# A change to a kernel

A Trainium2 kernel in raw Bass. Each change is traced through the code before it is run; then its result is given, and at the end why.

## The inputs

From the reference program:

~~~python
kernel_name = 'mk_xattn_ffn_d2_seqx_r4_8f49d8'
~~~

The reference program's inputs, by name, type and shape:

~~~text
x: float32 [8, 256, 256]
ctx_768: float32 [8, 256, 192]
mask_BxS_bf1: bool [8, 256]
mask_BxS2_bf1: bool [8, 256]
L0_xattn_Wq: float32 [256, 128]
L0_xattn_Wk: float32 [192, 128]
L0_xattn_Wv: float32 [192, 256]
L0_xattn_W_film_in: float32 [256, 512]
L0_xattn_b_film_in: float32 [512]
L0_xattn_W_film_out: float32 [256, 512]
L0_xattn_b_film_out: float32 [512]
L0_xattn_g_norm_in: float32 [256]
L0_xattn_b_norm_in: float32 [256]
L0_xattn_g_norm_out: float32 [256]
L0_xattn_b_norm_out: float32 [256]
L0_xattn_g_ffn: float32 [256]
L0_xattn_b_ffn: float32 [256]
L0_xattn_W1: float32 [256, 1024]
L0_xattn_b1: float32 [1024]
L0_xattn_W2: float32 [1024, 256]
L0_xattn_b2: float32 [256]
L0_xattn_log_dt: float32 [256]
L0_xattn_A_re: float32 [256, 64]
L0_xattn_A_im: float32 [256, 64]
L0_xattn_C_re: float32 [256, 64]
L0_xattn_C_im: float32 [256, 64]
L0_xattn_D_skip: float32 [256]
L0_xattn_mod_gate: float32 []
L0_ffn_q_nw: float32 [255, 256]
L0_ffn_q_nb: float32 [255]
L0_ffn_q_w1: float32 [256, 256, 16]
L0_ffn_q_b1: float32 [256, 16]
L0_ffn_q_w2: float32 [256, 16, 256]
L0_ffn_q_b2: float32 [256, 256]
L0_ffn_k_nw: float32 [255, 256]
L0_ffn_k_nb: float32 [255]
L0_ffn_k_w1: float32 [256, 256, 16]
L0_ffn_k_b1: float32 [256, 16]
L0_ffn_k_w2: float32 [256, 16, 256]
L0_ffn_k_b2: float32 [256, 256]
L0_ffn_v_nw: float32 [255, 256]
L0_ffn_v_nb: float32 [255]
L0_ffn_v_w1: float32 [256, 256, 16]
L0_ffn_v_b1: float32 [256, 16]
L0_ffn_v_w2: float32 [256, 16, 256]
L0_ffn_v_b2: float32 [256, 256]
L0_ffn_f_nw: float32 [255, 256]
L0_ffn_f_nb: float32 [255]
L0_ffn_f_w1: float32 [256, 256, 16]
L0_ffn_f_b1: float32 [256, 16]
L0_ffn_f_w2: float32 [256, 16, 256]
L0_ffn_f_b2: float32 [256, 256]
L1_xattn_wq: float32 [256, 256]
L1_xattn_bq: float32 [256]
L1_xattn_wk: float32 [192, 256]
L1_xattn_bk: float32 [256]
L1_xattn_wv: float32 [192, 256]
L1_xattn_bv: float32 [256]
L1_xattn_wo: float32 [256, 256]
L1_xattn_bo: float32 [256]
L1_ffn_router_w: float32 [256, 8]
L1_ffn_router_bias: float32 []
L1_ffn_gate_w: float32 [8, 256, 128]
L1_ffn_up_w: float32 [8, 256, 128]
L1_ffn_down_w: float32 [8, 128, 256]
L1_ffn_s_gate_w: float32 [256, 512]
L1_ffn_s_up_w: float32 [256, 512]
L1_ffn_s_down_w: float32 [512, 256]
~~~

## The kernel

This version passes the check below. Parts that the changes do not touch are left out, as marked.

~~~python
from contextlib import ExitStack
import numpy as np
import concourse.bass as bass
from concourse import mybir
ALU = mybir.AluOpType
ACT = mybir.ActivationFunctionType
AX_X = mybir.AxisListType.X
F32 = mybir.dt.float32
BF16 = mybir.dt.bfloat16
I32 = mybir.dt.int32
U8 = mybir.dt.uint8
P = 128
B = 8
S = 256
D = 256
# ... lines 16 to 18 left out
DC = D // P
NT = B * ST
H0, DH0, TOPK = 4, 32, 32
HID = 4 * D
HC = HID // P
# ... lines 24 to 28 left out
NN, NL, LW, DEPTH = 255, 256, 16, 8
# ... lines 30 to 40 left out
GL = 16
NG = NL // GL
GH = GL * LW
# ... lines 44 to 72 left out
    def __init__(self, eng, handle, turn=0, per=0):
# ... lines 74 to 78 left out
    def wait(self, n=None):
# ... lines 80 to 87 left out
class Core:
    def __init__(self, nc, ctx, dram):
        self.nc, self.ctx, self.dram, self.own = nc, ctx, dram, []
# ... lines 91 to 104 left out
    def sb(self, ctx, name, shape, dt=F32, side="left"):
        return ctx.enter_context(self.nc.sbuf_tensor(name, shape, dt, side=side))
# ... lines 107 to 110 left out
        for part, n in zip(parts, sizes):
# ... lines 112 to 121 left out
    def ps(self, ctx, name, shape, dt=F32):
        return ctx.enter_context(self.nc.psum_tensor(name, shape, dt))
# ... lines 124 to 129 left out
    def phase(self, stage, *args, **kwargs):
        self.own = []
        stage(self, *args, **kwargs)
        self.nc.clear_and_free_semaphores(self.own)
# ... lines 134 to 143 left out
class FirstWeights:
    LOADS, LATE = 16, 7
    def __init__(self, core, ctx):
        self.dram = core.dram
        def sb(name, shape, dt=F32):
            return core.sb(ctx, "a_" + name, shape, dt)
# ... lines 150 to 159 left out
        w1, b1 = sb("w1", [P, DC, HID]), sb("b1", [P, HC])
        w2 = sb("w2", [P, HC, D])
# ... lines 162 to 199 left out
def first_stage(core, ctx, kr, ki, weights, leaves, tokens):
    nc, dram = core.nc, core.dram
    R = H0 * ST
    HALF = R // 2
    HD = D // 2
    with ExitStack() as own:
        def sb(name, shape, dt=F32):
            return core.sb(own, name, shape, dt)
# ... lines 208 to 219 left out
        turn = sb("s4_turned_spectrum", [P, 2, D])
# ... lines 221 to 226 left out
        part = [part0, part1]
# ... lines 228 to 284 left out
        y_first, y_sb, y_ps = sig("a_y_first"), sig("a_y"), sig("a_y_ps")
        xt_pre, xt_sb = sig("a_xt_pre"), sig("a_xt")
        h_var, h_rs, h_sb = sig("a_h_var"), sig("a_h_rstd"), sig("a_h")
# ... lines 288 to 302 left out
        with nc.Block() as block:
# ... lines 304 to 331 left out
            def _(pool):
# ... lines 333 to 356 left out
                def film_gains():
# ... lines 358 to 369 left out
                    for n, at, add in ((0, 0, g_in), (0, D, b_in)):
                        here = film[n][unit, 0, at:at + D]
                        pool.tensor_tensor(here, here, add[unit], ALU.add).then_inc(film_set, 1)
                    here = film[1][unit, 0, 0:D]
                    pool.tensor_scalar(here, here, 1.0, None, ALU.add).then_inc(film_set, 1)
# ... lines 375 to 401 left out
                def block_products(m):
                    x, y, part = ([t[:, n].rearrange("p (j d) -> p j d", j=2) for n in range(k)]
                                  for t, k in ((spec, 2), (yspec, 2), (prod, 4)))
                    own = [t[:, 0:1].to_broadcast([P, 2, D]) for t in (kr, ki)]
# ... lines 406 to 413 left out
                    pool.tensor_tensor(y[1], part[2], part[3], ALU.add).then_inc(y_first.s, 1)
# ... lines 415 to 422 left out
                    pool.tensor_tensor(y[1][:, 1], y[1][:, 1], part[2][:, 0], ALU.add
                                       ).then_inc(y_sb.s, 1)
# ... lines 425 to 491 left out
            def _(act):
# ... lines 493 to 564 left out
                def projected(f):
                    reached(act, proj_ps, f)
                    released(act, score_ps, f)
                    own = slice(0, 2 if f < 2 else 1)
                    act.activation(qk[:, own], pB[:, own], ACT.Copy).then_inc(proj_sb.s, 1)
# ... lines 570 to 594 left out
                def step(i):
# ... lines 596 to 604 left out
                    if has(e):
# ... lines 606 to 610 left out
                        last.then_inc(h_sb.s, 1)
# ... lines 612 to 692 left out
                for t, ps in ((kr, pC), (ki, pH)):
                    act.activation(t[:], ps[:], ACT.Copy, scale=2.0).then_inc(spectrum_in, 1)
# ... lines 695 to 960 left out
            def _(pe):
# ... lines 962 to 1084 left out
                def step(i):
# ... lines 1086 to 1163 left out
                    if has(m):
# ... lines 1165 to 1176 left out
                        last.then_inc(y_ps.s, 1)
# ... lines 1178 to 1194 left out
def standard_factors(core, pool, do, out, hold, var, halves=None):
# ... lines 1196 to 1211 left out
    def __init__(self, core, ctx, name, kinds, tiles=ST, lasting=False):
        self.core, self.kinds, self.tiles = core, kinds, tiles
# ... lines 1214 to 1241 left out
UNITS = NT + NG8 - 1
# ... lines 1243 to 1251 left out
class Leaves:
# ... lines 1253 to 1256 left out
        self.unit_leaf = core.sb(ctx, "unit_leaf", [P, NG8])
# ... lines 1258 to 1265 left out
    def build(self, pool, do):
        do(pool.memset(self.path[:], 0.0))
        for level in range(DEPTH):
            nodes = 1 << level
            for c in range(1 if level < DEPTH - 1 else 2):
                for half, sign in enumerate((-1.0, 1.0)):
                    here = self.path[:, c, :].rearrange("p (a h i) -> p a h i", a=nodes, h=2)
                    here = here[:, :, half, :]
# ... lines 1274 to 1278 left out
        for h in range(2):
            here = self.table[:, h, 0:NG8]
# ... lines 1281 to 1291 left out
        here = self.bit[:]
# ... lines 1293 to 1295 left out
        do(pool.affine_select(out=here, in_=here, compare_op=ALU.is_ge, fill=0.0, base=WORD - 1,
# ... lines 1297 to 1304 left out
    def convert(self, dve, do):
# ... lines 1306 to 1316 left out
        do.mark(dve.tensor_copy(self.unit_leaf[:], units))
        do.mark(dve.tensor_tensor(self.bit[:], self.bit[:], self.power[:].bitcast(F32), ALU.mult))
    CONVERT_STEPS = 10
class GroupWeights:
    def __init__(self, core, ctx):
        self.w1 = core.sb(ctx, "leaf_w1", [P, DC, NG8 * P])
        self.w2 = core.sb(ctx, "leaf_w2", [P, NG8 * D])
# ... lines 1324 to 1329 left out
    def load_pair(self, sp, f, pair):
        at = (f * PAIRS8 + pair) * P
        rows = self.rows[at:at + P]
        for c in range(DC):
            sp.dma_start(self.w1[:, c, pair * GH:(pair + 1) * GH],
                         rows[:, c * GH:(c + 1) * GH]).then_inc(self.pair_in[pair], 16)
        sp.dma_start(self.w2[:, pair * 2 * D:(pair + 1) * 2 * D],
# ... lines 1337 to 1343 left out
class Places:
    def __init__(self, core, ctx, nf):
        self.groups = core.sb(ctx, f"groups{nf}", [P, nf, NT, NG8], BF16)
        self.earlier = core.sb(ctx, f"earlier_groups{nf}", [P, nf, NT + 1, NG8], BF16)
class Routing:
    NF = 3
    ITEMS = B + 2 * B
    def __init__(self, core, ctx, tokens, leaves, places, rows, nw, xnT, banks, spaces):
        self.core, self.tokens, self.leaves = core, tokens, leaves
        self.places, self.rows, self.nw, self.xnT = places, rows, nw, xnT
        def sb(n, shape, dt=F32):
            return core.sb(ctx, "r_" + n, shape, dt)
# ... lines 1356 to 1358 left out
        psX, psL, psS = banks
        self.psT = psX[0][:].rearrange("p (c s) -> p c s", c=DC)
        self.psG = psX[1][:, 0:ST * (NG8 + 1)].rearrange("p (t g) -> p t g", t=ST)
        self.psL, self.psS = ([b[:].rearrange("p (c s) -> p c s", c=2) for b in part]
                              for part in (psL, psS))
        self.loaded = [core.sem(f"r_loaded{f}") for f in range(self.NF)]
        (self.ready, self.var, self.rs, self.norm, self.T_ps, self.T_sb, self.L_ps, self.side_sb,
         self.S_ps, self.leaf_sb, self.G_ps, self.G_sb, self.routed, self.rows_out) = (
            core.sem("r_" + n) for n in ("ready", "var", "factor_out", "norm", "T_ps", "T_sb", "L_ps",
                                         "side_sb", "S_ps", "leaf_sb", "G_ps", "G_sb", "routed",
# ... lines 1369 to 1395 left out
    def act_find(self, act, n):
        act.wait_ge(self.S_ps, n + 1)
        if n >= 2:
            act.wait_ge(self.G_ps, n - 1)
        act.activation(self.leaf[n % 2][:], self.psS[n % 2], ACT.Relu, bias=self.leaves.margin[:]
                       ).then_inc(self.leaf_sb, 1)
    def act(self, act):
        self.act_turned(act, 0)
        for i in range(self.ITEMS + 1):
# ... lines 1405 to 1408 left out
    def dve_first(self, dve, do):
# ... lines 1410 to 1419 left out
        self.leaves.convert(dve, do)
# ... lines 1421 to 1446 left out
    def dve_take(self, dve, do, n):
        b, f = self.item(n)
        groups, earlier = self.places.groups, self.places.earlier
        dve.wait_ge(self.G_ps, n + 1)
        at = slice(b * ST, (b + 1) * ST)
        do.mark(dve.tensor_copy(groups[:, f, at, :], self.psG[:, :, 0:NG8]))
        dve.tensor_copy(self.rows[:, at, leaf_at(f)], self.psG[:, :, NG8]).then_inc(self.G_sb, 1)
        for t in range(b * ST, (b + 1) * ST):
            do.wait()
            last = dve.tensor_tensor(earlier[:, f, t + 1, :], earlier[:, f, t, :],
                                     groups[:, f, t, :], ALU.add)
# ... lines 1458 to 1483 left out
    def pe_follow(self, pe, n):
# ... lines 1485 to 1487 left out
        for h in range(2):
            for c, k in enumerate((P, self.MASKED)):
                last = pe.matmul(self.psS[n % 2][:, h, :],
                                 self.leaves.path[0:k, c, h * P:(h + 1) * P],
                                 self.side[n % 2][0:k, c, :], start=(c == 0), stop=(c == 1))
        last.then_inc(self.S_ps, 1)
    def pe_look_up(self, pe, n):
# ... lines 1495 to 1497 left out
        for t in range(ST):
            for h in range(2):
                last = pe.matmul(self.psG[:, t, :], self.leaf[n % 2][:, h, t * P:(t + 1) * P],
                                 self.leaves.table[:, h, :], start=(h == 0), stop=(h == 1))
        last.then_inc(self.G_ps, 1)
class LastBiases:
    def __init__(self, core, leaf_i, weights):
        self.core, self.leaf_i, self.weights = core, leaf_i, weights
        self.added = core.lasting_sem("last_biases_added")
    def add(self, pool, b):
        for t in range(b * ST, (b + 1) * ST):
            pool.indirect_dma_start(
                self.core.x[:, t, :], None, self.core.dram["group_b2"],
                bass.IndirectOffsetOnAxis(self.leaf_i[:, t, 3:4], 0),
# ... lines 1512 to 1515 left out
    def sync_ahead(self, sp):
        self.weights.load(sp)
# ... lines 1518 to 1529 left out
class RowsAhead:
    BATCHES = 4
    def __init__(self, core, ctx):
        self.core = core
# ... lines 1534 to 1537 left out
    def pool(self, pool, rest):
        for b in range(self.BATCHES):
            for n in range(2):
                if b:
                    pool.wait_ge(self.landed[b - 1][n], 16 * ST)
                for t in range(ST):
                    pool.indirect_dma_start(
                        self.rows[:, b, n, t, :], None, self.core.sorted_y[n],
                        bass.IndirectOffsetOnAxis(
                            self.core.back[:, n, b * ST + t:b * ST + t + 1], 0)
                        ).then_inc(self.landed[b][n], 16)
                    rest(pool)
def group_products(core, name, first, nf, leaves, weights, places, rows, beside, gelu=False,
# ... lines 1551 to 1556 stand in the diff
            return core.sb(own, f"{name}_{n}", shape, dt)
        run = [sb(f"start{n}", [P, NG8 // 2 + NG8]) for n in range(2)]
        reach, below = sb("reach", [P, NG8]), sb("below", [P, 2, NG8])
        passed, step = sb("passed", [P, 2]), sb("step", [P, nf])
        words = sb("words", [1, WORDS, nf], I32)
        slot = sb("slot", [P, nf, NT])
        token_i, leaf_row = (sb(n, [P, nf, NT], I32) for n in ("token_i", "row_leaf"))
        sorted_leaf = sb("sorted_leaf", [P, nf, NT])
# ... lines 1565 to 1570 left out
            "numbered", "found_ps", "found_in", "column_in"))
        xT, nw = core.shared(own, f"{name}_xT", [[DC + 1, NT * P]], [[3, DC, NN]])
        if nf > 1:
            ys = [sb("y", [P, NT * D]), ahead.space]
            xnT = ahead.space[:].rearrange("p (b c s) -> p b c s", b=B, c=DC)
        else:
# ... lines 1577 to 1587 stand in the diff
                                              "words_in"))
        slots_in, chain = core.sem(name + "_slots_in"), core.sem(name + "_steps")
        tile_in = [core.sem(f"{name}_tile_in{n}") for n in range(RING)]
        seeded = [core.sem(f"{name}_seeded{t}") for t in range(NT)]
        stored = [[core.sem(f"{name}_stored{n}_{t}") for t in range(NT)] for n in range(min(nf, 2))]
        x_ps, x_sb, w_sb, h_ps, h_act, h_sb, y_ps, y_sb, blank = (
            core.sem(f"{name}_{n}") for n in ("x_ps", "x_sb", "w_sb", "h_ps", "h_act", "h_sb",
                                              "y_ps", "y_sb", "blank"))
# ... lines 1596 to 1603 stand in the diff
            return f * UNITS + u
        def tile_needed(u):
            return min(u, NT - 1)
        def last_unit(t):
            return min(t + NG8 - 1, UNITS - 1)
        def read_words(eng, f):
            eng.wait_ge(words_in, f + 1)
            return [eng.value_load(words[0:1, w, f:f + 1], min_val=0, max_val=(1 << WORD) - 1)
                    for w in range(WORDS)]
        LATER = 36
        def read_later(eng, found, f, u):
            if f == 0 and u == LATER:
                for k in range(1, nf):
                    found.append(read_words(eng, k))
        def next_group(eng, found, f, u, group):
            if u == 0:
                return 0
            at = u - 1
            bit = eng.alloc_register(f"{name}_bit{f}_{u}")
            here = eng.alloc_register(f"{name}_group{f}_{u}")
            eng.reg_alu(bit, found[f][at // WORD], at % WORD, ALU.logical_shift_right)
            eng.reg_alu(bit, bit, 1, ALU.bitwise_and)
            eng.reg_add(here, group, bit)
            return eng.snap(here, min_val=max(0, u - NT + 1), max_val=min(u, NG8 - 1))
        with nc.Block() as block:
            @block.gpsimd
            def _(pool):
                under_way, rest = [], Rests(core, own, name)
                def gather(f, t):
# ... lines 1633 to 1639 left out
                    under_way.append((tile_in[n % RING], 16 * (n // RING + 1)))
                    pool.indirect_dma_start(
                        xs[n % RING][:], None, core.rows_x if route else core.rows_f,
                        bass.IndirectOffsetOnAxis(token_i[:, f, t:t + 1], 0)
                        ).then_inc(tile_in[n % RING], 16)
                    rest(pool)
                def seed(f, t):
                    if f == 1 and t == 0:
                        pool.wait_ge(route.G_sb, route.ITEMS)
# ... lines 1649 to 1652 left out
                    under_way.append((seeded[t], 16 * (f + 1)))
                    pool.indirect_dma_start(
                        ys[f % 2][:, t * D:(t + 1) * D], None, core.dram["group_b2"],
                        bass.IndirectOffsetOnAxis(leaf_row[:, f, t:t + 1], 0)
# ... lines 1657 to 1660 left out
                if route:
                    route.pool(pool)
                    pool.wait_ge(route.rows_out, 16 * B)
# ... lines 1664 to 1666 left out
                    for f in range(1, nf):
# ... lines 1668 to 1673 left out
                    pool.wait_ge(slots_in, nf)
# ... lines 1675 to 1686 left out
            def _(sp):
                def store(f, t):
                    sp.wait_ge(y_sb, no(f, last_unit(t)) + 1)
                    sp.dma_start(core.sorted_y[first + f][t * P:(t + 1) * P, :],
                                 ys[f % 2][:, t * D:(t + 1) * D]).then_inc(stored[f % 2][t], 16)
                def pair(f, j):
                    sp.wait_ge(y_ps, no(f - 1, min(2 * j + NT + 1, UNITS)))
                    weights.load_pair(sp, first + f, j)
                if route:
                    route.sync(sp)
                    weights.load_biases(sp)
                    for j in range(PAIRS8):
                        weights.load_pair(sp, first, j)
                        if j % 2:
                            route.store(sp, j // 2)
                for f in range(nf):
                    if f + 1 < nf:
# ... lines 1704 to 1711 left out
                if not route:
# ... lines 1713 to 1715 left out
                for t in range(NT):
                    store(nf - 1, t)
                for n, part in enumerate(stored):
                    for t in range(NT):
                        sp.wait_ge(part[t], 16 * len(range(n, nf, 2)))
            @block.scalar
            def _(act):
                def turned(f, t):
                    n = f * NT + t
                    act.wait_ge(x_ps, n + 1)
                    if f:
                        act.wait_ge(y_ps, no(f - 1, last_unit(t)) + 1)
                    act.activation(xT[:, :, t * P:(t + 1) * P],
                                   psX[n % 2][:, 0:(DC + 1) * P].rearrange("p (c k) -> p c k",
                                                                           k=P), ACT.Copy
                                   ).then_inc(x_sb, 1)
                def fetch(f, u, g):
                    if u < NG8 and u % 2 == 0:
                        act.wait_ge(weights.pair_in[u // 2],
                                    weights.PAIR * (pair_base + f + 1))
                    n = no(f, u)
                    if n >= 3:
                        act.wait_ge(h_ps, n - 2)
                    act.activation(w1[n % 3][:], weights.w1[:, :, bass.ds(g * P, P)], ACT.Copy
                                   ).then_inc(w_sb, 1)
# ... lines 1741 to 1749 stand in the diff
                if route:
                    route.act(act)
# ... lines 1752 to 1773 stand in the diff
                LOW = NG8 // 2
                here = at[:].rearrange("p t g -> p (t g)")
                def starts(f, k):
                    if k == 0:
                        dve.wait_ge(counted, f + 1)
# ... lines 1779 to 1786 left out
                def steps(f, k):
                    if k == 0:
# ... lines 1789 to 1792 left out
                        do(dve.scalar_tensor_tensor(reach[:], reach[:], float(NT - 1),
                                                    leaves.group_no[:], ALU.min, ALU.add))
                    else:
                        for j in range(2):
                            do.mark(dve.tensor_scalar(below[:, j], reach[:],
                                                      leaves.row_no[:, j:j + 1], None, ALU.is_le))
# ... lines 1799 to 1802 left out
                def slots(f, k):
                    if k == 0:
                        dve.wait_ge(ranked, f + 1)
                        ranks = psZ if f else psY[0]
# ... lines 1807 to 1809 left out
                        do(dve.tensor_tensor(here, here, places.groups[:, f]
# ... lines 1811 to 1814 left out
                def pack(f):
                    dve.wait_ge(words_ps, f + 1)
                    dve.tensor_copy(words[0:1, :, f], (psZ if f else psX[0])[0:1, 0:WORDS]
                                    ).then_inc(words_in, 1)
                def rank_later(f, u):
                    if f or nf == 1:
# ... lines 1821 to 1849 left out
                def number_tokens():
                    dve.wait_ge(column_in, 1)
                    do.mark(dve.tensor_copy(column[:], column_i[:]))
                    do(dve.tensor_scalar(tile_no[:], leaves.token_no[:], leaves.row_no[:, 0:1],
                                         None, ALU.subtract))
                def locate(f, k):
                    tile, place = tile_row[:, 0], tile_row[:, 1]
                    if k == 0:
# ... lines 1858 to 1870 left out
                        do(dve.tensor_scalar(ids[:, :, 1], is_tile[:], leaves.row_no[:, 0:1], None,
# ... lines 1872 to 1880 left out
                def found_tokens(f):
                    dve.wait_ge(found_ps, f + 1)
                    found = psZ[:, 0:3 * NT].rearrange("p (k t) -> p k t", k=3)
                    do.mark(dve.tensor_copy(sorted_leaf[:, f], found[:, 2]))
                    do(dve.tensor_copy(tile_row[:, 0], found[:, 0]))
                    do.mark(dve.tensor_tensor(token_i[:, f], tile_row[:, 0], found[:, 1], ALU.add))
                    do.mark(dve.tensor_tensor(
                        leaf_row[:, f], sorted_leaf[:, f],
                        leaves.offset[:, first + f:first + f + 1].to_broadcast([P, NT]), ALU.add))
                    do.wait()
                    dve.tensor_copy(tile_row[:, 1, 0:1], tile_row[:, 0, 0:1]).then_inc(found_in, 1)
# ... lines 1892 to 1901 stand in the diff
                        return
                    dve.memset(ys[f % 2][:, t * D:(t + 1) * D], 0.0).then_inc(blank, 1)
                def add(f, u, g):
                    n = no(f, u)
                    dve.wait_ge(y_ps, n + 1)
                    if n:
                        dve.wait_ge(y_sb, n)
                    if nf == 1:
                        dve.wait_ge(blank, f * NT + tile_needed(u) + 1)
# ... lines 1911 to 1917 stand in the diff
                    route.dve_first(dve, do)
                    number_tokens()
                    for i in range(route.ITEMS + 2):
                        if i + 2 < B:
                            route.dve_normal(dve, i + 2)
                        if i < route.ITEMS:
                            route.dve_sides(dve, i)
                        if i >= 2:
                            route.dve_take(dve, do, i - 2)
# ... lines 1927 to 1962 left out
                        locate(0, k)
                    found_tokens(0)
                    for k in range(2):
                        steps(0, k)
                    pack(0)
# ... lines 1968 to 1982 stand in the diff
                    rank_later(f, u)
            @block.tensor
            def _(pe):
                def turn(f, t):
                    n = f * NT + t
                    if t == 0:
                        pe.wait_ge(found_in, f + 1)
                    pe.wait_ge(tile_in[n % RING], 16 * (n // RING + 1))
                    if n >= 2:
                        pe.wait_ge(x_sb, n - 1)
                    for c in range(DC):
                        pe.transpose(psX[n % 2][:, c * P:(c + 1) * P],
                                     xs[n % RING][:, c * P:(c + 1) * P], core.ident[:])
                    pe.transpose(psX[n % 2][:, DC * P:(DC + 1) * P],
                                 sorted_leaf[:, f, t:t + 1].to_broadcast([P, P]),
                                 core.ident[:]).then_inc(x_ps, 1)
                def hidden(f, u, g):
# ... lines 2000 to 2018 stand in the diff
                        pe.wait_ge(route.routed, f + 1)
                    if f:
                        pe.wait_ge(found_in, f)
                    if f > 1:
                        pe.wait_ge(words_in, f)
                    pe.matmul(psZ[:, 0:NG8], core.ones_bf[:], places.earlier[:, f, NT, :],
                              start=True, stop=True).then_inc(counted, 1)
                def rank(f):
                    if f:
                        pe.wait_ge(count_in, f + 1)
                    out = psZ if f else psY[0]
                    pe.matmul(out[:], leaves.tri[:], places.groups[:, f].rearrange("p t g -> p (t g)"),
# ... lines 2031 to 2034 left out
                def words_of(f):
# ... lines 2036 to 2038 left out
                    elif route:
                        pe.wait_ge(route.T_sb, B)
                    out = psZ if f else psX[0]
                    for w in range(WORDS):
                        last = pe.matmul(out[0:1, w:w + 1], leaves.bit[:, w:w + 1], step[:, f:f + 1],
# ... lines 2044 to 2054 left out
                def rank_later(f, u):
                    if f or nf == 1:
# ... lines 2057 to 2069 left out
                if route:
                    route.pe_turn(pe, 0)
                    for i in range(route.ITEMS + 2):
                        if i + 1 < B:
                            route.pe_turn(pe, i + 1)
                        if i < route.ITEMS:
                            route.pe_logits(pe, i)
                        if 1 <= i <= route.ITEMS:
                            route.pe_follow(pe, i - 1)
# ... lines 2079 to 2081 left out
                        if i >= 2:
                            route.pe_look_up(pe, i - 2)
# ... lines 2084 to 2095 left out
                    words_of(0)
                found = [read_words(pe, 0)]
                if route:
                    pe.wait_ge(slots_in, 1)
                    pe.wait_ge(route.G_sb, route.ITEMS)
                    pe.wait_ge(route.leaf_sb, route.ITEMS)
# ... lines 2102 to 2122 stand in the diff
    nc, dram = core.nc, core.dram
    MASKED, SLOTS4 = 127, 4
    with ExitStack() as own:
        def sb(n, shape, dt=F32):
            return core.sb(own, "t_" + n, shape, dt)
# ... lines 2128 to 2136 left out
        psQ = [core.ps(own, f"t_psQ{n}", [P, DC, S]) for n in range(2)]
        psS = core.ps(own, "t_psS", [P, ST, S])
        psO, psY = core.ps(own, "t_psO", [P, ST, D]), core.ps(own, "t_psY", [P, DC, S])
        psL, psF = core.ps(own, "t_psL", [P, 2, S]), core.ps(own, "t_psF", [P, 2, S])
        psG = core.ps(own, "t_psG", [P, ST, NG8 + 1])
# ... lines 2142 to 2145 left out
        (s_ps, max_sb, p_sb, pT_ps, pT_sb, o_ps, y_sb, kept, yT_ps, yT_sb, l_ps, side_sb,
         f_ps, leaf_sb, g_ps, g_sb) = (
            core.sem("t_" + n) for n in ("s_ps", "max_sb", "p_sb", "pT_ps", "pT_sb",
                                         "o_ps", "y_sb", "y_kept", "yT_ps", "yT_sb", "l_ps",
                                         "side_sb", "f_ps", "leaf_sb", "g_ps", "g_sb"))
        mchain, ychain, cchain = (core.sem("t_dve_" + n) for n in ("max", "y", "count"))
        def landed(eng, b, n):
            if n < 2 and b < ahead.BATCHES:
                eng.wait_ge(ahead.landed[b][n], 16 * ST)
            else:
                for here in rows_in[b % SLOTS4][n]:
                    eng.wait_ge(here, 16 * (b // SLOTS4 + (n == 2)))
# ... lines 2158 to 2161 left out
        with nc.Block() as block:
            @block.sync
            def _(sp):
                def store(b):
                    sp.wait_ge(y_sb, b + 1)
# ... lines 2167 to 2174 left out
                for b in range(B):
                    for pair in range(2 * b, 2 * b + 2):
                        weights.load_pair(sp, 3, pair)
# ... lines 2178 to 2182 left out
            def _(pool):
                under_way, rest = [], Rests(core, own, "t")
                def fetch(b, n):
                    for t in range(ST):
                        if len(under_way) >= UNDER_WAY:
                            pool.wait_ge(*under_way[-UNDER_WAY])
                        here = rows_in[b % SLOTS4][n][t]
                        pool.indirect_dma_start(
                            rows_of(b, n)(t), None, core.sorted_y[n],
                            bass.IndirectOffsetOnAxis(
                                core.back[:, n, b * ST + t:b * ST + t + 1], 0)
                            ).then_inc(here, 16)
                        under_way.append((here, 16 * (b // SLOTS4 + (n == 2))))
                        rest(pool)
                for b in range(ahead.BATCHES):
                    fetch(b, 2)
                for b in range(ahead.BATCHES, B):
                    for n in range(2):
                        fetch(b, n)
                    pool.wait_ge(o_ps, b - SLOTS4 + 1)
                    fetch(b, 2)
            @block.scalar
            def _(act):
                def turned(b, n):
                    act.wait_ge(qk_ps[n], b + 1)
                    if b:
                        act.wait_ge(s_ps, b)
                    act.activation(qkT[n][:], psQ[n][:], ACT.Copy).then_inc(qk_sb[n], 1)
# ... lines 2211 to 2217 left out
                def y_turned(b):
# ... lines 2219 to 2221 left out
                    act.activation(yT[:], psY[:], ACT.Copy).then_inc(yT_sb, 1)
                def find(b):
# ... lines 2224 to 2226 left out
                    act.activation(leaf[:], psF[:], ACT.Relu, bias=leaves.margin[:]
                                   ).then_inc(leaf_sb, 1)
                for k in range(B + 3):
# ... lines 2230 to 2232 left out
                    if a < B:
                        turned(a, 0)
                    if 0 <= c < B:
                        y_turned(c)
                    if a < B:
                        turned(a, 1)
                        weigh(a)
            @block.vector
            def _(dve):
# ... lines 2242 to 2250 left out
                def result(b):
# ... lines 2252 to 2254 left out
                    for t in range(ST):
                        here = rows[:, b * ST + t, 0:D]
                        last = dve.scalar_tensor_tensor(here, psO[:, t, :],
                                                        share[b % 2][:, t:t + 1], here,
                                                        ALU.mult, ALU.add)
                    last.then_inc(y_sb, 1)
                    do.end()
                def keep(b):
                    dve.wait_ge(y_sb, b + 1)
# ... lines 2264 to 2279 left out
                def take(b):
# ... lines 2281 to 2283 left out
                    dve.tensor_tensor(leaf_i[:, at, 3], psG[:, :, NG8],
                                      leaves.offset[:, 3:4].to_broadcast([P, ST]), ALU.add)
                    do.mark(dve.tensor_copy(places.groups[:, 0, at, :], psG[:, :, 0:NG8]))
                    dve.tensor_copy(rows[:, at, leaf_at(3)], psG[:, :, NG8]).then_inc(g_sb, 1)
                    for t in range(b * ST, (b + 1) * ST):
                        do.wait()
                        do.mark(dve.tensor_tensor(places.earlier[:, 0, t + 1, :],
                                                  places.earlier[:, 0, t, :],
                                                  places.groups[:, 0, t, :], ALU.add))
# ... lines 2293 to 2314 left out
            def _(pe):
# ... lines 2316 to 2321 left out
                def turn(b, n):
                    landed(pe, b, n)
                    if b:
                        pe.wait_ge(qk_sb[n], b)
                    transposes(psQ[n], rows_of(b, n)).then_inc(qk_ps[n], 1)
# ... lines 2327 to 2339 left out
                def values(b):
                    pe.wait_ge(pT_sb, b + 1)
                    landed(pe, b, 2)
                    if b:
                        pe.wait_ge(y_sb, b)
# ... lines 2345 to 2350 left out
                def turn_y(b):
                    pe.wait_ge(y_sb, b + 1)
                    if b:
                        pe.wait_ge(yT_sb, b)
                    transposes(psY, lambda t: rows[:, b * ST + t, 0:D]).then_inc(yT_ps, 1)
# ... lines 2356 to 2364 left out
                def follow(b):
# ... lines 2366 to 2368 left out
                    for h in range(2):
                        for c, k in enumerate((P, MASKED)):
                            last = pe.matmul(psF[:, h, :], leaves.path[0:k, c, h * P:(h + 1) * P],
# ... lines 2372 to 2414 left out
        def sb(n, shape):
            return core.sb(ctx, "c_" + n, shape, side="right")
# ... lines 2417 to 2444 left out
def second_attention(core, weights, last, ahead, moe_front):
    nc, dram = core.nc, core.dram
    QK_SLOTS = 3
    with ExitStack() as own:
        def sb(n, shape, dt=F32):
            return core.sb(own, "c_" + n, shape, dt)
# ... lines 2451 to 2465 left out
        psY = [core.ps(own, f"c_psY{n}", [P, 2, S]) for n in range(4)]
# ... lines 2467 to 2944 left out
MT = 4
# ... lines 2946 to 2952 left out
        def sb(n, shape, dt=F32):
            return core.sb(ctx, "m_" + n, shape, dt)
# ... lines 2955 to 2982 left out
        self.core = core
# ... lines 2984 to 3010 left out
def moe(core, weights, front):
    nc, dram = core.nc, core.dram
    TURNS = B * S // MS
    with ExitStack() as own:
        def sb(n, shape, dt=F32):
            return core.sb(own, "m_" + n, shape, dt)
# ... lines 3017 to 3029 left out
        psX = core.ps(own, "m_psX", [P, MT, D])
        sig = core.flag
        norm, t_ps, t_sb = front.norm, front.t_ps, front.t_sb
        r_ps, cen, exps, weights, shared, out_sb = (
# ... lines 3034 to 3040 left out
        with nc.Block() as block:
            @block.sync
            def _(sp):
                with sp.Fori(0, TURNS) as i:
                    reached(sp, out_sb, i)
                    sp.dma_start(out[:, bass.ds(i * MT, MT), :], acc[:]).then_inc(stored, 16)
# ... lines 3047 to 3074 left out
            def _(dve):
# ... lines 3076 to 3082 left out
                def router_weights(do, i):
# ... lines 3084 to 3105 left out
                    dve.tensor_tensor(wt[:], wt[:], total[:].unsqueeze(2).to_broadcast(e8),
                                      ALU.mult).then_inc(weights.s, 1)
# ... lines 3108 to 3203 left out
def program(nc, dram):
    with ExitStack() as ctx:
        core = Core(nc, ctx, dram)
        leaf_i = core.sb(ctx, "leaf_rows", [P, NT, 4], I32)
        with ExitStack() as tables:
            leaves = Leaves(core, tables)
            tokens = TokenFactors(core, tables)
            with ExitStack() as first:
                kr = core.sb(first, "kernel_re", [P, 2, D])
                ki = core.sb(first, "kernel_im", [P, 2, D])
                weights = FirstWeights(core, first)
                core.phase(first_stage, first, kr, ki, weights, leaves, tokens)
            with ExitStack() as ffn:
                weights = GroupWeights(core, ffn)
# ... lines 3218 to 3234 left out
def _layout(inputs):
# ... lines 3236 to 3245 left out
    for f in "qkvf":
        w1 = a.pop(f"L0_ffn_{f}_w1").reshape(NG, GL, DC, P, LW).transpose(0, 3, 2, 1, 4)
        b1 = a.pop(f"L0_ffn_{f}_b1").reshape(NG, GH // P, P).transpose(0, 2, 1)
        w2 = a.pop(f"L0_ffn_{f}_w2").reshape(NG, GH // P, P, D).transpose(0, 2, 1, 3)
# ... lines 3250 to 3303 left out
~~~

## The check

Each version is built for the chip and then run in the instruction-level simulator with its race detector on. The run must end, and the outputs must be finite and agree with the reference within bounds. A version can fail by a data race, a semaphore race, a deadlock, NaN or inf, wrong values, a read of memory that it has not written, or a refusal by the build. The simulator fills memory that was never written with NaN and refuses most reads of bytes that still belong to an earlier tile.

## Change 1, to the kernel above

~~~diff
--- before.py
+++ after.py
@@ -1551,6 +1551,7 @@
                    tokens=None, ahead=None):
     nc = core.nc
     RING = 11 if nf > 1 else NT
+    DEEP = 4
     HALF_K = 0.5 * (P - 1)
     with ExitStack() as own:
         def sb(n, shape, dt=F32):
@@ -1577,11 +1578,10 @@
             ys, xnT = [sb("y", [P, NT * D])], None
         at = sb("at", [P, NT, NG8])
         w1 = [sb(f"w1_{n}", [P, DC, P]) for n in range(3)]
-        acts = sb("act", [P, 2, P])
-        act_h = [acts[:, n] for n in range(2)]
-        hT = [sb(f"hT{n}", [P, P]) for n in range(2)]
-        psX, psH = ([core.ps(own, f"{name}_ps{w}{n}", [P, 512]) for n in range(2)] for w in "XH")
-        psY = [core.ps(own, f"{name}_psY{n}", [P, 512]) for n in range(3)]
+        acts = sb("act", [P, DEEP, P])
+        hT = [acts[:, n] for n in range(DEEP)]
+        psX, psH, psY = ([core.ps(own, f"{name}_ps{w}{n}", [P, 512]) for n in range(k)]
+                         for w, k in (("X", 2), ("H", 3), ("Y", 2)))
         psZ = core.ps(own, f"{name}_psZ", [P, 512])
         counted, count_in, ranked, steps_at, words_ps, words_in = (
             core.sem(f"{name}_{n}") for n in ("counted", "count_in", "ranked", "steps_at", "words_ps",
@@ -1596,8 +1596,8 @@
         route = None
         if tokens:
             route = Routing(core, own, tokens, leaves, places, rows, nw, xnT,
-                            (psX, psH, psY[1:3]),
-                            [part[:].bitcast(BF16) for part in (*w1, acts)])
+                            (psX, psH[0:2], (psY[1], psH[2])),
+                            [w[:].bitcast(BF16) for w in w1] + [acts[:, 0:2].bitcast(BF16)])
         pair_base = weights.loads
         weights.loads += nf
         def no(f, u):
@@ -1741,9 +1741,9 @@
                 def activate(f, u, g):
                     n = no(f, u)
                     act.wait_ge(h_ps, n + 1)
-                    if n >= 2:
-                        act.wait_ge(h_sb, n - 1)
-                    act.activation(act_h[n % 2][:], psH[n % 2][:, 0:P],
+                    if n >= DEEP:
+                        act.wait_ge(y_ps, n - DEEP + 1)
+                    act.activation(hT[n % DEEP], psH[n % 3][:, 0:P],
                                    ACT.Gelu if gelu else ACT.Relu,
                                    bias=weights.b1[:, first + f, bass.ds(g, 1)]
                                    ).then_inc(h_act, 1)
@@ -1752,22 +1752,25 @@
                 act.wait_ge(weights.b1_in, 16 * 4)
                 found = [read_words(act, 0)]
                 groups = [next_group(act, found, 0, 0, 0)]
-                groups.append(next_group(act, found, 0, 1, groups[0]))
-                fetch(0, 0, groups[0])
-                fetch(0, 1, groups[1])
-                for t in range(3):
+                for u in range(1, 3):
+                    groups.append(next_group(act, found, 0, u, groups[u - 1]))
+                for u in range(3):
+                    if route and u == 2:
+                        act.wait_ge(route.G_ps, route.ITEMS)
+                    fetch(0, u, groups[u])
+                for t in range(4):
                     turned(0, t)
                 order = [(f, u) for f in range(nf) for u in range(UNITS)]
                 for n, (f, u) in enumerate(order):
                     read_later(act, found, f, u)
-                    if n + 2 < len(order):
-                        groups.append(next_group(act, found, *order[n + 2], groups[n + 1]))
-                        fetch(*order[n + 2], groups[n + 2])
+                    if n + 3 < len(order):
+                        groups.append(next_group(act, found, *order[n + 3], groups[n + 2]))
+                        fetch(*order[n + 3], groups[n + 3])
                     activate(f, u, groups[n])
-                    if u + 3 < NT:
-                        turned(f, u + 3)
-                    elif u + 3 >= UNITS and f + 1 < nf:
-                        turned(f + 1, u + 3 - UNITS)
+                    if u + 4 < NT:
+                        turned(f, u + 4)
+                    elif u + 4 >= UNITS and f + 1 < nf:
+                        turned(f + 1, u + 4 - UNITS)
             @block.vector
             def _(dve):
                 do = Chain(dve, chain)
@@ -1892,10 +1895,8 @@
                 def leaf_only(f, u, g):
                     n = no(f, u)
                     dve.wait_ge(h_act, n + 1)
-                    if n >= 2:
-                        dve.wait_ge(y_ps, n - 1)
-                    dve.scalar_tensor_tensor(hT[n % 2][:], xT[:, DC, bass.ds(g * -P + u * P, P)],
-                                             leaves.unit_leaf[:, bass.ds(g, 1)], act_h[n % 2][:],
+                    dve.scalar_tensor_tensor(hT[n % DEEP], xT[:, DC, bass.ds(g * -P + u * P, P)],
+                                             leaves.unit_leaf[:, bass.ds(g, 1)], hT[n % DEEP],
                                              ALU.is_equal, ALU.mult).then_inc(h_sb, 1)
                 def clear(f, t):
                     if nf > 1:
@@ -1911,7 +1912,7 @@
                     elif u < NT:
                         dve.wait_ge(seeded[u], 16 * (f + 1))
                     here = ys[f % 2][:, bass.ds(g * -D + u * D, D)]
-                    dve.tensor_tensor(here, psY[n % 3][:, 0:D], here, ALU.add).then_inc(y_sb, 1)
+                    dve.tensor_tensor(here, psY[n % 2][:, 0:D], here, ALU.add).then_inc(y_sb, 1)
                 for r in run:
                     do(dve.memset(r[:], 0.0))
                 if route:
@@ -1968,15 +1969,17 @@
                 found = [read_words(dve, 0)]
                 for t in range(3):
                     clear(0, t)
-                g = next_group(dve, found, 0, 0, 0)
-                leaf_only(0, 0, g)
+                groups = [next_group(dve, found, 0, 0, 0)]
+                groups.append(next_group(dve, found, 0, 1, groups[0]))
+                for u in range(2):
+                    leaf_only(0, u, groups[u])
                 order = [(f, u) for f in range(nf) for u in range(UNITS)]
                 for n, (f, u) in enumerate(order):
-                    now = g
+                    now = groups[n]
                     read_later(dve, found, f, u)
-                    if n + 1 < len(order):
-                        g = next_group(dve, found, *order[n + 1], now)
-                        leaf_only(*order[n + 1], g)
+                    if n + 2 < len(order):
+                        groups.append(next_group(dve, found, *order[n + 2], groups[n + 1]))
+                        leaf_only(*order[n + 2], groups[n + 2])
                     if nf == 1 and u + 3 < NT:
                         clear(f, u + 3)
                     add(f, u, now)
@@ -2000,19 +2003,19 @@
                     n = no(f, u)
                     pe.wait_ge(x_sb, f * NT + tile_needed(u) + 1)
                     pe.wait_ge(w_sb, n + 1)
-                    if n >= 2:
-                        pe.wait_ge(h_act, n - 1)
+                    if n >= 3:
+                        pe.wait_ge(h_act, n - 2)
                     for c in range(DC):
-                        last = pe.matmul(psH[n % 2][:, 0:P], w1[n % 3][:, c, :],
+                        last = pe.matmul(psH[n % 3][:, 0:P], w1[n % 3][:, c, :],
                                          xT[:, c, bass.ds(g * -P + u * P, P)], start=(c == 0),
                                          stop=(c == DC - 1))
                     last.then_inc(h_ps, 1)
                 def output(f, u, g):
                     n = no(f, u)
                     pe.wait_ge(h_sb, n + 1)
-                    if n >= 3:
-                        pe.wait_ge(y_sb, n - 2)
-                    pe.matmul(psY[n % 3][:, 0:D], hT[n % 2][:], weights.w2[:, bass.ds(g * D, D)],
+                    if n >= 2:
+                        pe.wait_ge(y_sb, n - 1)
+                    pe.matmul(psY[n % 2][:, 0:D], hT[n % DEEP], weights.w2[:, bass.ds(g * D, D)],
                               start=True, stop=True).then_inc(y_ps, 1)
                 def count(f):
                     if route:
@@ -2102,21 +2105,21 @@
                     pe.wait_ge(route.side_sb, route.ITEMS)
                 order = [(f, u) for f in range(nf) for u in range(UNITS)]
                 groups = [next_group(pe, found, 0, 0, 0)]
-                groups.append(next_group(pe, found, 0, 1, groups[0]))
+                for u in range(1, 3):
+                    groups.append(next_group(pe, found, 0, u, groups[u - 1]))
                 turn(0, 0)
-                turn(0, 1)
-                hidden(0, 0, groups[0])
-                turn(0, 2)
-                hidden(0, 1, groups[1])
+                for u in range(3):
+                    turn(0, u + 1)
+                    hidden(0, u, groups[u])
                 for n, (f, u) in enumerate(order):
-                    if u + 3 < NT:
-                        turn(f, u + 3)
-                    elif u + 3 >= UNITS and f + 1 < nf:
-                        turn(f + 1, u + 3 - UNITS)
+                    if u + 4 < NT:
+                        turn(f, u + 4)
+                    elif u + 4 >= UNITS and f + 1 < nf:
+                        turn(f + 1, u + 4 - UNITS)
                     read_later(pe, found, f, u)
-                    if n + 2 < len(order):
-                        groups.append(next_group(pe, found, *order[n + 2], groups[n + 1]))
-                        hidden(*order[n + 2], groups[n + 2])
+                    if n + 3 < len(order):
+                        groups.append(next_group(pe, found, *order[n + 3], groups[n + 2]))
+                        hidden(*order[n + 3], groups[n + 3])
                     output(f, u, groups[n])
                     rank_later(f, u)
 def token_attention(core, leaves, weights, places, rows, leaf_i, ahead):
~~~

### Trace

1. The diff, hunk by hunk.
- `DEEP = 4` is new.
- `acts` goes from [P, 2, P] to [P, 4, P], and `hT` becomes its four slices. The two separate `hT` tiles and `act_h` go. PSUM becomes X 2, H 3, Y 2, beside `psZ`.
- `Routing` gets `(psX, psH[0:2], (psY[1], psH[2]))` and `acts[:, 0:2]` as its fourth space.
- `activate` writes `hT[n % DEEP]` from `psH[n % 3]` and waits on `y_ps`, not `h_sb`.
- Act prologue: three fetches, a `G_ps` wait before the third, four `turned`; lookahead 3 and 4.
- `leaf_only` works in place on `hT[n % DEEP]`; its `y_ps` wait goes.
- `add` reads `psY[n % 2]`.
- The vector loop runs `leaf_only` two units ahead.
- `hidden` uses `psH[n % 3]`; `output` uses `psY[n % 2]`.
- The tensor loop runs `hidden` three ahead and `turn` four ahead.

2. Sizes. NT is 16; a pair holds GH = 256 columns, which is two groups of 128, so NG8 is 32 and UNITS is 47. PSUM was 2+2+3+1 = 8 banks and is 2+3+2+1 = 8. In SBUF, `acts` gains 1024 bytes per partition and the old `hT` pair gives back 1024. The fourth space is still [P, 2, P] fp32 before the bitcast, 1024 bytes. No growth.

3. Is `hT[n % 4]` reused too early? `activate(4)` waits for `y_ps` 4 - 4 + 1 = 1, which is `output(0)`, the last reader of slot 0. That output waited for `h_sb` 1, so `leaf_only(0)` is ordered too. At n = 20 the wait is 17, `output(16)`; at n = 46 it is 43, `output(42)`. Between them, `leaf_only(n)` waits for `h_act` n+1, and `output(n)` for `h_sb` n+1. The removed `y_ps` wait in `leaf_only` is covered by that in `activate`. The in-place operand has identical input and output patterns, and both SBUF tensor inputs start at partition 0, so the Trainium skill's warning about two inputs in different quadrants does not apply.

4. PSUM rotation. `hidden(3)` writes `psH[0]` after `h_act` 1, the read by `activate(0)`; `hidden(46)` waits for 44, `activate(43)`, the same bank. `output(2)` writes `psY[0]` after `y_sb` 1, `add(0)`; `output(46)` waits for 45, `add(44)`. `fetch(3)` still waits for `h_ps` 1, so `w1[0]` is free. These close.

5. Hand-over from routing. Can `hidden(0, 2)` write `psH[2]` while `act_find` reads it as `psS[1]`? The tensor engine first waits `route.leaf_sb, route.ITEMS`, which covers every such read, and the same wait covers `psY[1]`. `psH[0:2]` is `psL`, read by the side pass and covered by `side_sb`. `rank(0)` uses `psY[0]`, outside the routing set, and `slots_in` 1 is waited for before the outputs.

6. Can early fetches overwrite routing tiles in `w1`? Act has passed `S_ps` = ITEMS in its last `act_find`, so every reader of `side` is done. The readers of `leaf` end at `G_ps` = ITEMS, and the added wait stands before `fetch(0, 2)`. The assignment of spaces to names is left out; the third and fourth as `leaf` fits the old order, where `fetch(0, 1)` had no `G_ps` wait. `hT[0]` and `hT[1]` are written only after that wait. The wait cannot block: the look-ups need `leaf_sb`, already issued by act, and `G_sb` from the vector engine.

7. Prologue on three queues. PE: turn 0; turn 1, hidden 0; turn 2, hidden 1; turn 3, hidden 2. Act: fetch 0, 1, 2, turned 0 to 3. `turn(2)` waits for `x_sb` 1 and `turn(3)` for 2, each met by `turned` calls whose tiles are already turned. `hidden(2)` needs `x_sb` 3 and `w_sb` 3. No cycle.

8. Steady loop: is there a cycle? Vector iteration n issues `leaf_only(n+2)`, which needs `activate(n+2)`. Act reaches that after `turned(n+5)` of its iteration n+1, so PE must have begun iteration n+1. PE's iteration n needs `h_sb` n+1 (vector iteration n-2), `y_sb` n-1 (`add(n-2)`), `w_sb` n+4 (act iteration n) and `x_sb` n+4 (act iteration n-1). For n = 5: `h_sb` 6, `y_sb` 4, `w_sb` 9, `x_sb` 9, all earlier. The last units issue no further `hidden` or `leaf_only` and drain.

9. Boundary between f values. `turn(1, 0)` comes at u = 43, `hidden(1, 0)` at u = 44. `turned(1, 0)` waits for `y_ps` 32, and `turned(1, 3)`, at u = 46, for 35; both outputs are past. `fetch(1, 0)`, at act u = 44, needs pair 0, reloaded after `y_ps` 17. `found_in` for f = 1 must come before PE u = 43. The interleaving of pairs with stores is left out.

10. `rank_later` and the longer lead. Step 8 showed that, while turns last (n up to 10), PE must finish issuing `rank_later(n)` before the vector engine can pass `leaf_only(n+2)` in its own iteration n. Formerly only PE's iteration n-1 had to be through. A PE wait in `rank_later(0, n)` for something done in the vector `rank_later(0, n)` would now hang. A wait for vector iteration n-1 is fine: that iteration needs only `turn(n+4)`, at the start of PE iteration n. The schedule is left out, so this remains open.

11. `LATER = 36` is a second such place. Act at u = 36 runs `read_later` before `activate(36)` and waits for `words_in` up to 3. Vector iteration 34 now issues `leaf_only(36)`, so the last `pack` must sit at vector u ≤ 33; formerly iteration 35 issued it, and u = 34 sufficed. PE's `read_later` at u = 36 is looser, because vector iteration 36 needs only `hidden(38)`, issued at PE u = 35. The `pack` position is left out; the margin shrinks by one unit, and nothing printed shows it exhausted.

12. Remaining consumers. `add(n)` keeps its `y_sb` n wait, its seed waits and its blank waits. `clear` still runs three units ahead of its `add`. The matmul takes `hT` as a [P, P] fp32 SBUF slice and writes 256 fp32 columns, 1024 bytes, inside one bank. The `G_ps` wait has PE as its only incrementer, and no clear of it is printed inside the phase.

13. Weighing. Every printed buffer reuse is ordered by a wait. The riskiest new access is the early write of `w1[2]`, closed by `act.wait_ge(route.G_ps, route.ITEMS)`. The remaining danger is a hang through steps 10 or 11, resting on lines left out. The forecast is a pass, with deadlock as the principal alternative.

Verdict before the run: it passes the check (chance of passing: 73 in 100).

### Result

The version passed the check.

## Why change 1 passed

A near version failed with a data race:

~~~text
PsumBankConflict: PSUM bank conflict (core 0): Activation READ(gq_psH0) and the earlier PE WRITE(gq_psH0) both use PSUM bank 2, partitions 0-31, and nothing orders them: the earlier instruction is PE instruction #1374 and engine Activation is only synchronized with PE instructions through #1372.
Prior Instruction I-14347 :  PE Matmult out=[dt.float32@gq_psH0_set+128:[[512, 128], [1, 128]]] in=[dt.float32@gq_xT_set:R[PE_tmp_14345][[6144, 128], [1, 128]], dt.float32@gq_w1_2_set+128:[[256, 128], [1, 128]]] start_tensor_calc=False stop_tensor_calc=True tile_size=(128, 128) tile_position=(0, 0)  update:S[gq_h_ps]++1
[cut]
~~~

From that version to this one (the hunks that bear on the fault; 3 others are left out):

~~~diff
--- before.py
+++ after.py
@@ -1581,6 +1581,6 @@
         acts = sb("act", [P, DEEP, P])
         hT = [acts[:, n] for n in range(DEEP)]
-        psX, psH = ([core.ps(own, f"{name}_ps{w}{n}", [P, 512]) for n in range(2)] for w in "XH")
-        psY = [core.ps(own, f"{name}_psY{n}", [P, 512]) for n in range(3)]
+        psX, psH, psY = ([core.ps(own, f"{name}_ps{w}{n}", [P, 512]) for n in range(k)]
+                         for w, k in (("X", 2), ("H", 3), ("Y", 2)))
         psZ = core.ps(own, f"{name}_psZ", [P, 512])
         counted, count_in, ranked, steps_at, words_ps, words_in = (
@@ -1603,6 +1603,4 @@
         def no(f, u):
             return f * UNITS + u
-        def hidden_at(n):
-            return psH[n % 2][:, n % DEEP // 2 * P:(n % DEEP // 2 + 1) * P]
         def tile_needed(u):
             return min(u, NT - 1)
@@ -1746,5 +1744,5 @@
                     if n >= DEEP:
                         act.wait_ge(y_ps, n - DEEP + 1)
-                    act.activation(hT[n % DEEP], hidden_at(n),
+                    act.activation(hT[n % DEEP], psH[n % 3][:, 0:P],
                                    ACT.Gelu if gelu else ACT.Relu,
                                    bias=weights.b1[:, first + f, bass.ds(g, 1)]
@@ -2006,8 +2004,8 @@
                     pe.wait_ge(x_sb, f * NT + tile_needed(u) + 1)
                     pe.wait_ge(w_sb, n + 1)
-                    if n >= DEEP:
-                        pe.wait_ge(h_act, n - DEEP + 1)
+                    if n >= 3:
+                        pe.wait_ge(h_act, n - 2)
                     for c in range(DC):
-                        last = pe.matmul(hidden_at(n), w1[n % 3][:, c, :],
+                        last = pe.matmul(psH[n % 3][:, 0:P], w1[n % 3][:, c, :],
                                          xT[:, c, bass.ds(g * -P + u * P, P)], start=(c == 0),
                                          stop=(c == DC - 1))
~~~

The easiest place to break is reuse of a `psH` bank, now that PE runs `hidden` three units ahead. In this version `psH[n % 3]` gives units 0, 1 and 2 a bank each. The next user of bank 0 is `hidden(3)`, held by `pe.wait_ge(h_act, n - 2)`, that is `h_act` 1, the completed read by `activate(0)`.

The near version had two banks, two halves each: `psH[n % 2][:, n % DEEP // 2 * P:...]`, with a wait only from n = 4. The message names PE writing `gq_psH0_set+128` from `gq_w1_2_set`. Even n with the upper half and n % 3 = 2 fits n = 2, so the pair is likely `hidden(2)` against `activate(0)`, which reads columns 0 to 127. The columns are disjoint, the bank the same. Activation is synchronized through #1372, likely the last transpose of `turn(0, 3)`, which `turned(0, 3)` waits for; #1374 is then the second matmul of `hidden(2)`.

The deciding rule is in the message and in the Trainium skill's PSUM page: two engines must be ordered by bank and quadrant, not by address. The third bank is taken from `psY`, whose two-bank rotation `pe.wait_ge(y_sb, n - 1)` orders. By that page the near version would raise a collision on trn2 if the accesses overlap (not run).

The trace in hindsight. The forecast was right. Step 4 decided it: `hidden(3)` after `h_act` 1, and 46 after 44, both recounted and correct, close the bank reuse that sank the near version. One reason is false: step 11 says that vector iteration 36 needs only `hidden(38)` from PE, but its `add(36)` waits for `y_ps` 37, that is `output(36)`, which PE issues after its `read_later` at u = 36. For PE the last `pack` must therefore sit at vector u ≤ 35, which is still looser than 33, so the conclusion stands. Step 8's list also leaves out `h_act` n+1, which `hidden(n+3)` waits for and `activate(n)` gives in act iteration n; it makes no cycle. Step 6 inferred which spaces hold `leaf`; steps 9, 10 and 11 rested on left-out interleavings. The pass settles in the simulator that neither `rank_later` nor the `pack` position causes a hang; how much margin is left is still unseen. Step 13 ranked `w1[2]` as riskiest, while the near run broke at `psH`, which step 4 had already covered.

To carry over. When a matmul pipeline is deepened, count PSUM slots in whole banks per quadrant: splitting a bank into column halves adds no slot if one engine writes one half while another reads the other, unless a wait orders them.
